# A change to a kernel

A Trainium2 kernel in raw Bass. Each change is traced through the code before it is run; then its result is given, and at the end why.

## The inputs

From the reference program:

~~~python
kernel_name = 'mk_seq_postln_d1_jaxref_r8_74b03e'
~~~

The reference program's inputs, by name, type and shape:

~~~text
L0_attn_x: float32 [8, 1024, 128]
L0_attn_Wq: float32 [128, 128]
L0_attn_bq: float32 [128]
L0_attn_Wk1: float32 [128, 128]
L0_attn_bk1: float32 [128]
L0_attn_Wk2: float32 [128, 128]
L0_attn_bk2: float32 [128]
L0_attn_Wv1: float32 [128, 128]
L0_attn_bv1: float32 [128]
L0_attn_Wv2: float32 [128, 128]
L0_attn_bv2: float32 [128]
L0_attn_g1: float32 [16]
L0_attn_g2: float32 [16]
L0_attn_g3: float32 [16]
L0_attn_g4: float32 [16]
L0_attn_ln_g: float32 [128]
L0_attn_ln_b: float32 [128]
L0_attn_Wo: float32 [128, 128]
L0_attn_bo: float32 [128]
L0_ffn_router_w: float32 [8, 128]
L0_ffn_router_b: float32 [8]
L0_ffn_w1: float32 [8, 128, 512]
L0_ffn_b1: float32 [8, 512]
L0_ffn_w2: float32 [8, 512, 128]
L0_ffn_b2: float32 [8, 128]
L0_ffn_gamma: float32 [128]
L0_ffn_beta: float32 [128]
~~~

## The kernel

This version passes the check below. Parts that the changes do not touch are left out, as marked.

~~~python
from contextlib import ExitStack
import concourse.bass as bass
from concourse import mybir
BATCHES, SEQ, C, HEADS, FF = 8, 1024, 128, 16, 512
HEAD = C // HEADS
EPS = 1e-5
TILE = 128
SEQ_TILES = SEQ // TILE
TILES = 4
GROUP = TILES * TILE
SEQ_GROUPS = SEQ // GROUP
GROUPS = BATCHES * SEQ_GROUPS
FCH = FF // 128
XW = C + 2
EARLY = 5
def build(nc, x, Wq, bq, Wk1, bk1, Wk2, bk2, Wv1, bv1, Wv2, bv2, g1, g2, g3, g4, ln_g, ln_b, Wo, bo,
          w1, b1, w2, b2, gamma, beta, out):
    f32 = mybir.dt.float32
    f32r = mybir.dt.float32r
    ALU = mybir.AluOpType
    ACT = mybir.ActivationFunctionType
    x_v = x.rearrange("b (p t) c -> b p t c", t=SEQ_TILES)
    out_v = out.rearrange("b (p t) c -> b p t c", t=SEQ_TILES)
    ctx = ExitStack()
    with ctx:
        def sb(name, shape, dt=f32):
            return ctx.enter_context(nc.sbuf_tensor(name, shape, dt))
        def bank(name):
            return ctx.enter_context(nc.psum_tensor(name, [128, 512], f32))
        def sem(name):
            return ctx.enter_context(nc.semaphore(name))
        ident = sb("ident", [128, 128])
        ones = sb("ones", [128, 128])
        center = sb("center", [128, 2, 128])
        spread64 = sb("spread64", [128, 128], f32r)
        head_mask = sb("head_mask", [128, 128])
        w_raw = sb("w_raw", [128, 6, 128])
        AqT = sb("AqT", [128, XW])
        A_kv = sb("A_kv", [128, 5, 128])
        WoT = sb("WoT", [128, 128])
        Wog = sb("Wog", [128, 128])
        bv_rows = sb("bv_rows", [128, 2, 128])
        nbv_rows = sb("nbv_rows", [128, 2, 128])
        vec_rows = sb("vec_rows", [9, 128])
        g_row = sb("g_row", [1, 4, HEADS])
        scale_row = sb("scale_row", [1, 128])
        cols = sb("cols", [128, 9])
        g_rows = sb("g_rows", [128, 4, HEADS])
        gmask = sb("gmask", [128, 4, 128])
        lnb_wide = sb("lnb_wide", [128, 128])
        bo_rows = sb("bo_rows", [128, 128])
        u_rows = sb("u_rows", [128, 128])
        w1_sb = sb("w1_sb", [128, FF])
        w1_hi = sb("w1_hi", [128, FF], f32r)
        w1_lo = sb("w1_lo", [128, FF], f32r)
        w2_sb = sb("w2_sb", [128, FCH, C])
        b2_rows = sb("b2_rows", [128, C])
        gamma_rows = sb("gamma_rows", [128, C])
        beta_rows = sb("beta_rows", [128, C])
        eps_col = sb("eps_col", [128, 1])
        warm = sb("warm", [128, 1])
        minus = sb("minus", [128, TILES])
        X = sb("X", [128, BATCHES, SEQ_TILES, XW])
# ... lines 64 to 73 left out
        PT_sb = sb("PT_sb", [128, XW])
        PQ_hi = sb("PQ_hi", [128, 512], f32r)
        PQ_lo = sb("PQ_lo", [128, 256], f32r)
        xT_hi = sb("xT_hi", [128, GROUP], f32r)
        xT_lo = sb("xT_lo", [128, GROUP], f32r)
        z_sq = sb("z_sq", [128, TILES, C])
        z_sum = sb("z_sum", [128, TILES])
# ... lines 81 to 91 left out
        hT = sb("hT", [128, FCH, GROUP])
        st3 = sb("st3", [128, TILES // 2, 6])
        std3 = sb("std3", [128, TILES])
        rstd3 = sb("rstd3", [128, TILES])
        y2n = sb("y2n", [128, TILES, C])
        y2g = sb("y2g", [128, TILES, C])
        y3 = [sb(f"y3{i}", [128, TILES, C]) for i in range(2)]
        st4 = sb("st4", [128, TILES // 2, 6])
        std4 = sb("std4", [128, TILES])
        rstd4 = sb("rstd4", [128, TILES])
        mr4 = sb("mr4", [128, TILES])
        nb4 = sb("nb4", [128, TILES])
        res = [sb(f"res{i}", [128, TILES, C]) for i in range(2)]
        turn_ps = bank("turn_ps")
        z_ps = [bank("z_ps0"), bank("z_ps1")]
        up_ps = [bank("up_ps0"), bank("up_ps1"), bank("up_ps2")]
        down_ps = bank("down_ps")
        prep_ps = bank("prep_ps")
        last_ps = [down_ps[:, 0:2 * C], prep_ps[:, 0:2 * C]]
        vec_ps = z_ps[0][:, 0:73]
        u_ps = z_ps[0][:, 128:256]
        zw_ps = z_ps[1][:, 0:128]
        kv_ps = z_ps[1][:, :].rearrange("p (j c) -> p j c", c=128)
        kv_loaded = sem("kv_loaded")
        bv_loaded = sem("bv_loaded")
        vec_loaded = sem("vec_loaded")
        vec_turned = sem("vec_turned")
        cols_ready = sem("cols_ready")
        bo_loaded = sem("bo_loaded")
        qo_loaded = sem("qo_loaded")
        ffn_rows = sem("ffn_rows")
        x_loaded = [sem(f"x_loaded{b}") for b in range(BATCHES)]
        res_free = [sem("res_free0"), sem("res_free1")]
        const_set = sem("const_set")
        consts = sem("consts")
        kv_turned = sem("kv_turned")
        o_turned = sem("o_turned")
        lnb_ready = sem("lnb_ready")
        WoT_ready = sem("WoT_ready")
        center_ready = sem("center_ready")
        A_ready = sem("A_ready")
        u_done = sem("u_done")
        zw_done = sem("zw_done")
        zw_ready = sem("zw_ready")
        nbv_ready = sem("nbv_ready")
        masks_ready = sem("masks_ready")
        AqT_ready = sem("AqT_ready")
# ... lines 139 to 150 left out
        PT_out = sem("PT_out")
        PQhi_out = sem("PQhi_out")
        xThi_out = sem("xThi_out")
        sq_out = sem("sq_out")
# ... lines 155 to 164 left out
        xTlo_out = sem("xTlo_out")
        PQlo_out = sem("PQlo_out")
        r1_out = sem("r1_out")
        y1_out = sem("y1_out")
# ... lines 169 to 198 left out
        def wait(eng, s, value):
            if isinstance(value, int) and value <= 0:
                return
            eng.wait_ge(s, value)
        def two(stats, k):
            return stats[:, :, k:6:3]
        def pairs(t, i):
            return t[:, 2 * i:2 * i + 2, :].rearrange("p t c -> p c t")
        def y1_tile(t):
            return z_ps[t // 2][:, t % 2 * 256 + C:t % 2 * 256 + 256]
        def y1_pairs(i):
            return z_ps[i][:, :].rearrange("p (t c) -> p c t", c=2 * C)[:, C:2 * C, :]
        def y2_tile(t):
            return down_ps[:, t * C:(t + 1) * C]
        def y2_pairs(i):
            return down_ps[:, 2 * i * C:(2 * i + 2) * C].rearrange("p (t c) -> p c t", c=C)
        def y2_last(h, t):
            return last_ps[h][:, t * C:(t + 1) * C]
        def row(v):
            return v.rearrange("(o c) -> o c", o=1)
        def spread(v):
            return v.rearrange("(o c) -> o c", o=1).to_broadcast([128, C])
        def gram_bank(b):
            return {1: up_ps[2], 2: up_ps[0], 3: up_ps[1], 4: up_ps[0]}.get(b, prep_ps)
        def ev_bank(b):
            return up_ps[2] if b == 1 else prep_ps
        def rows(t, n=TILES):
            return t.unsqueeze(1).to_broadcast([128, n, 128])
        def head_cols():
            return head_mask[:, :].rearrange("p (h j) -> p h j", j=HEAD).unsqueeze(1).to_broadcast([128, 4, HEADS, HEAD])
        def half_y3(eng, h):
            two_tiles, own = slice(2 * h, 2 * h + 2), (GROUPS - 1) % 2
            eng.wait_ge(end_y2n, h + 1)
            eng.tensor_tensor(y2g[:, two_tiles, :], y2n[:, two_tiles, :], rows(gamma_rows[:, :], 2), ALU.mult).then_inc(end_y2g[h], 1)
            eng.wait_ge(end_y2g[h], 1)
            eng.wait_ge(x1beta_out, GROUPS)
            eng.tensor_tensor(y3[own][:, two_tiles, :], y2g[:, two_tiles, :], x1beta[own][:, two_tiles, :], ALU.add).then_inc(end_y3[h], 1)
        def s_out(dve, b):
            wait(dve, EV_out, b + 1)
            wait(dve, s_done, b + 1)
            for j in range(2):
                last = dve.scalar_tensor_tensor(out=S_sb[:, j, :], in0=V_sb[:, 1 - j, :],
                                                scalar=cols[:, j:j + 1],
                                                in1=prep_ps[:, j * 128:(j + 1) * 128],
                                                op0=ALU.mult, op1=ALU.add)
            last.then_inc(S_out, 1)
# ... lines 245 to 260 left out
            eng.tensor_tensor(M_sb[:, :], M_half[:, :], S12g[:, 0, :], ALU.add).then_inc(M_out, 1)
        class Step:
            def __init__(self, n):
                self.n, self.s = n, n % 2
                def has(k):
                    return 0 <= n + k < GROUPS
                self.cur, self.prev, self.prev2 = has(0), has(-1), has(-2)
                self.last = n == GROUPS - 1
                self.nxt, self.nxt2 = has(1), has(2)
                self.prep = n == -1 or (n != 0 and n % 2 == 0 and has(2))
                self.ready = 1 if n == 0 else self.prepared() if self.prep and n != -1 else None
                self.gram = n % 2 == 1 and has(3) and self.seq(3) >= EARLY
            def prepared(self):
                return self.n + 2 if self.n < 0 else self.seq(2)
            def seq(self, k):
                return (self.n + k) // SEQ_GROUPS
        def run_steps(body):
            for n in range(-2, GROUPS):
                body(Step(n))
        VECTORS = 16 * (4 + 6)
        FFN_ROWS = 16 * 5
        block = ctx.enter_context(nc.Block())
        @block.sync
        def _(sp):
            def load_x(b):
                sp.dma_start(X[:, b, :, 0:C], x_v[b, :, :, :]).then_inc(x_loaded[b], 16)
            for g in range(SEQ_GROUPS):
                sp.sem_inc(res_free[g], 16)
            load_x(0)
            for i, w in enumerate((Wk1, Wk2)):
                sp.dma_start(w_raw[:, 2 + i, :], w[:, :]).then_inc(kv_loaded, 16)
            for i, v in enumerate((bk1, bk2, ln_g, ln_b, bq)):
                sp.dma_start(vec_rows[i:i + 1, :], row(v)).then_inc(vec_loaded, 16)
            for i, g in enumerate((g1, g3, g4, g2)):
                sp.dma_start(g_row[:, i, :], row(g)).then_inc(vec_loaded, 16)
            sp.dma_start(vec_rows[5:9, :], b1[0, :].rearrange("(k c) -> k c", c=128)).then_inc(vec_loaded, 16)
            for b in range(1, BATCHES):
                load_x(b)
            def store(b):
                for g in range(1 if b == BATCHES - 1 else SEQ_GROUPS):
                    wait(sp, res_out, b * SEQ_GROUPS + (g + 1))
                    sp.dma_start(out_v[b, :, g * TILES:(g + 1) * TILES, :], res[g][:, :, :]).then_inc(res_free[g], 16)
            for b in range(BATCHES):
                store(b)
            for h in range(2):
                t = TILES + 2 * h
                sp.wait_ge(end_res, h + 1)
                sp.dma_start(out_v[BATCHES - 1, :, t:t + 2, :], res[1][:, 2 * h:2 * h + 2, :]).then_inc(res_free[1], 16)
            sp.wait_ge(res_free[0], 16 * (BATCHES + 1))
            sp.wait_ge(res_free[1], 16 * (BATCHES + 2))
        @block.gpsimd
        def _(pool):
            pool.memset(ident[:, :], 0.0).then_inc(const_set, 1)
            pool.memset(head_mask[:, :], 1.0).then_inc(const_set, 1)
            pool.wait_ge(const_set, 1)
            pool.affine_select(out=ident[:, :], in_=ident[:, :], compare_op=ALU.not_equal, fill=1.0, base=0,
                               pattern=[[-1, 128]], channel_multiplier=1).then_inc(consts, 1)
            pool.memset(X[:, :, :, C:C + 1], 1.0)
            pool.memset(X[:, :, :, C + 1:XW], 0.0)
            pool.memset(ones[:, :], 1.0)
            pool.memset(center[:, 0, :], -1.0 / C)
            pool.memset(eps_col[:, :], EPS)
            pool.memset(minus[:, :], -1.0)
            pool.memset(scale_row[:, :], 1.0 / (SEQ * SEQ))
            pool.memset(AqT[:, C + 1:XW], 0.0).then_inc(consts, 1)
            pool.wait_ge(const_set, 2)
            blocks = head_mask[:, :].rearrange("p (h j) -> p h j", j=HEAD)
            pool.affine_select(out=blocks, in_=blocks, compare_op=ALU.is_ge, fill=0.0, base=0,
                               pattern=[[-HEAD, HEADS], [0, HEAD]], channel_multiplier=1).then_inc(const_set, 1)
            pool.wait_ge(const_set, 3)
            pool.affine_select(out=blocks, in_=blocks, compare_op=ALU.is_ge, fill=0.0, base=HEAD - 1,
                               pattern=[[HEAD, HEADS], [0, HEAD]], channel_multiplier=-1).then_inc(const_set, 1)
            for i, w in enumerate((Wo, Wq)):
                pool.dma_start(w_raw[:, 4 + i, :], w[:, :]).then_inc(qo_loaded, 16)
            for dst, v in ((b2_rows, b2[0, :]), (beta_rows, beta), (gamma_rows, gamma)):
                pool.dma_start(dst[:, :], spread(v)).then_inc(ffn_rows, 16)
            pool.dma_start(w1_sb[:, :], w1[0, :, :]).then_inc(ffn_rows, 16)
            pool.dma_start(w2_sb[:, :, :], w2[0, :, :].rearrange("(k p) c -> p k c", p=128)).then_inc(ffn_rows, 16)
            pool.wait_ge(const_set, 4)
            pool.wait_ge(cols_ready, 1)
            pool.tensor_tensor(gmask[:, :, :].rearrange("p i (h j) -> p i h j", j=HEAD),
                               g_rows[:, :, :].unsqueeze(3).to_broadcast([128, 4, HEADS, HEAD]),
                               head_cols(), ALU.mult).then_inc(masks_ready, 1)
            def result_bias(m):
                wait(pool, r4_out, m + 1)
                wait(pool, res_out, m)
                pool.tensor_tensor(mr4[:, :].rearrange("p (i t) -> p i t", t=2), two(st4, 1),
                                   rstd4[:, :].rearrange("p (i t) -> p i t", t=2), ALU.mult).then_inc(mr4_out, 1)
                wait(pool, mr4_out, m + 1)
                pool.tensor_tensor(nb4[:, :], mr4[:, :], minus[:, :], ALU.mult).then_inc(nb4_out, 1)
            def body(st):
                n, s = st.n, st.s
                if st.prep and st.n >= 0:
                    prepare(pool, st.prepared())
                    if st.prev2:
                        result_bias(n - 2)
                if st.prev and not st.last:
                    wait(pool, y2n_out, n)
                    pool.tensor_tensor(y2g[:, :, :], y2n[:, :, :], rows(gamma_rows[:, :]), ALU.mult).then_inc(y2g_out, 1)
                    wait(pool, y2g_out, n)
                    wait(pool, x1beta_out, n)
                    wait(pool, res_out, n - 2)
                    pool.tensor_tensor(y3[(s - 1) % 2][:, :, :], y2g[:, :, :], x1beta[(s - 1) % 2][:, :, :], ALU.add).then_inc(y3_out, 1)
                if st.prev2 and not st.prep:
                    result_bias(n - 2)
                if st.nxt2:
                    m = n + 2
                    b, g = st.seq(2), s
                    pool.wait_ge(x_loaded[b], 16)
                    if st.n == -2:
                        pool.wait_ge(u_ready, 1)
                    wait(pool, y1_out, m - 1)
                    pool.tensor_tensor(xu[s % 2][:, :, :], X[:, b, g * TILES:(g + 1) * TILES, 0:C],
                                       rows(u_rows[:, :]), ALU.add).then_inc(xu_out, 1)
                if st.n == -1:
                    prepare(pool, 1)
                if st.nxt:
                    m = n + 1
                    wait(pool, x1_out, m + 1)
                    if st.n == -1:
                        pool.wait_ge(ffn_rows, FFN_ROWS)
                    wait(pool, y2_out, m - 1)
                    pool.tensor_tensor(x1b2[(s + 1) % 2][:, :, :], x1[:, :, :], rows(b2_rows[:, :]), ALU.add).then_inc(x1b2_out, 1)
                    wait(pool, y3_out, m - 1)
                    pool.tensor_tensor(x1beta[(s + 1) % 2][:, :, :], x1[:, :, :], rows(beta_rows[:, :]), ALU.add).then_inc(x1beta_out, 1)
            run_steps(body)
            half_y3(pool, 0)
        @block.scalar
        def _(act):
            for i, w in enumerate((Wv1, Wv2)):
                act.dma_start(w_raw[:, i, :], w[:, :]).then_inc(kv_loaded, 16)
            for i, v in enumerate((bv1, bv2)):
                act.dma_start(bv_rows[:, i, :], spread(v)).then_inc(bv_loaded, 16)
            act.dma_start(bo_rows[:, :], spread(bo)).then_inc(bo_loaded, 16)
            act.wait_ge(consts, 2)
            act.activation(warm[:, :], eps_col[:, :], ACT.Sqrt)
            act.activation(spread64[:, :], ones[:, :], ACT.Copy, scale=1.0 / 64)
            def less_bv():
                act.wait_ge(bv_loaded, 16 * 2)
                act.activation(nbv_rows[:, 0, :], bv_rows[:, 1, :], ACT.Copy, scale=float(SEQ))
                act.activation(nbv_rows[:, 1, :], bv_rows[:, 0, :], ACT.Copy, scale=float(SEQ)).then_inc(nbv_ready, 1)
            def output_weights():
                act.wait_ge(consts, 2)
                act.wait_ge(cols_ready, 1)
                act.activation(lnb_wide[:, :], ones[:, :], ACT.Copy, scale=cols[:, 3:4]).then_inc(lnb_ready, 1)
                act.wait_ge(o_turned, 1)
                act.activation(WoT[:, :], down_ps[:, 0:128], ACT.Copy).then_inc(WoT_ready, 1)
                act.activation(Wog[:, :], down_ps[:, 0:128], ACT.Copy, scale=cols[:, 2:3]).then_inc(WoT_ready, 1)
                act.wait_ge(zw_done, 1)
                act.activation(center[:, 1, :], zw_ps, ACT.Copy).then_inc(zw_ready, 1)
            def std(src, dst, done, scale):
                act.activation(dst[:, :], src, ACT.Sqrt, bias=eps_col[:, :], scale=scale).then_inc(done, 1)
            def squares(m):
                wait(act, r1_out, m)
                for t in range(TILES):
                    if t % 2 == 0:
                        wait(act, z_done, m * 2 + (t // 2 + 1))
                    act.activation(z_sq[:, t, :], z_ps[t // 2][:, t % 2 * 256:t % 2 * 256 + C], ACT.Square,
                                   accum_out=z_sum[:, t:t + 1]).then_inc(sq_out, 1)
                wait(act, sq_out, m * TILES + TILES)
                std(z_sum[:, :], std1, std1_out, 1.0 / C)
            def PT_copy(b):
                wait(act, pt_done, b + 1)
                wait(act, p_done, b)
                act.activation(PT_sb[:, :], prep_ps[:, 0:XW], ACT.Copy).then_inc(PT_out, 1)
            def PQ_upper(b):
                wait(act, p_done, b + 1)
                wait(act, z_done, b * (SEQ_GROUPS * 2))
                act.activation(PQ_hi[:, :], prep_ps[:, :], ACT.Copy).then_inc(PQhi_out, 1)
            def result(m, buf, q):
                wait(act, nb4_out, m + 1)
                wait(act, res_free[buf], 16 * (q + 1))
                for t in range(TILES):
                    last = act.activation(res[buf][:, t, :], y3[buf][:, t, :], ACT.Identity,
                                          scale=rstd4[:, t:t + 1], bias=nb4[:, t:t + 1])
                last.then_inc(res_out, 1)
            def xT_upper(m):
                wait(act, xT_done, m + 1)
                wait(act, z_done, m * 2)
                wait(act, xTlo_out, m)
                act.activation(xT_hi[:, :], turn_ps[:, :], ACT.Copy).then_inc(xThi_out, 1)
            def gram_out(b):
                wait(act, gram_done, b + 1)
                act.activation(G_sb[:, b, :], gram_bank(b)[:, 0:XW], ACT.Copy).then_inc(G_out, 1)
            def relu(st, k):
                n = st.n
                wait(act, up_done, n * FCH + (k + 1))
                act.activation(hT[:, k, :], up_ps[k % len(up_ps)][:, :], ACT.Relu, bias=cols[:, 5 + k:6 + k]).then_inc(relu_out, 1)
            def body(st):
                n, s = st.n, st.s
                if st.n == -2:
                    gram_out(0)
                    less_bv()
                    xT_upper(0)
                    output_weights()
                    gram_out(1)
                if st.prev:
                    wait(act, st3_out, n)
                    std(two(st3, 2), std3, std3_out, 1.0 / C)
                if st.nxt:
                    squares(n + 1)
                if st.cur:
                    if st.n == 0:
                        act.wait_ge(ffn_rows, FFN_ROWS)
                    relu(st, 0)
                    relu(st, 1)
                    relu(st, 2)
                    relu(st, 3)
                if st.prev2:
                    wait(act, st4_out, n - 1)
                    std(two(st4, 2), std4, std4_out, 1.0 / C)
                if st.n == -1:
                    xT_upper(1)
                    gram_out(2)
                    gram_out(3)
                if st.nxt:
                    wait(act, st2_out, n + 2)
                    wait(act, r2_out, n + 1)
                    std(two(st2, 2), std2, std2_out, 1.0 / C)
                if st.nxt2 and st.n >= 0:
                    xT_upper(n + 2)
                if st.prep:
                    PT_copy(st.prepared())
                if st.ready is not None:
                    PQ_upper(st.ready)
                if st.prev2:
                    result(n - 2, s % 2, st.seq(-2))
                if st.nxt:
                    m = n + 1
                    wait(act, x1T_done, m + 1)
                    wait(act, up_done, m * FCH)
                    wait(act, x1lo_out, m)
                    act.activation(x1T_hi[:, :], turn_ps[:, :], ACT.Copy).then_inc(x1hi_out, 1)
                if st.n == -1:
                    gram_out(4)
                if st.gram:
                    gram_out(st.seq(3))
            run_steps(body)
            def half_std(stats, dst, h, ready, done):
                act.wait_ge(ready, h + 1)
                act.activation(dst[:, 2 * h:2 * h + 2], stats[:, h, 2:6:3], ACT.Sqrt,
                               bias=eps_col[:, :], scale=1.0 / C).then_inc(done, 1)
            half_std(st3, std3, 0, end_st3, end_std3)
            act.wait_ge(st4_out, GROUPS - 1)
            std(two(st4, 2), std4, std4_out, 1.0 / C)
            half_std(st3, std3, 1, end_st3, end_std3)
            result(GROUPS - 2, GROUPS % 2, BATCHES - 1)
            half_std(st4, std4, 0, end_st4, end_std4)
            half_std(st4, std4, 1, end_st4, end_std4)
        @block.vector
        def _(dve):
            dve.wait_ge(consts, 2)
            dve.tensor_tensor(center[:, 0, :], center[:, 0, :], ident[:, :], ALU.add).then_inc(center_ready, 1)
            dve.wait_ge(kv_turned, 1)
            dve.tensor_tensor(A_kv[:, 0:2, :], kv_ps[:, 0:2, :], rows(ident[:, :], 2), ALU.add)
            dve.tensor_tensor(A_kv[:, 2, :], kv_ps[:, 0, :], ident[:, :], ALU.add)
            dve.tensor_tensor(A_kv[:, 3:5, :], kv_ps[:, 2:4, :], rows(ident[:, :], 2), ALU.add).then_inc(A_ready, 1)
            dve.wait_ge(vec_turned, 1)
            dve.tensor_copy(g_rows[:, :, :].rearrange("p i h -> p (i h)"), vec_ps[:, 9:73])
            dve.tensor_copy(cols[:, :], vec_ps[:, 0:9]).then_inc(cols_ready, 1)
            def factors():
                dve.wait_ge(cols_ready, 1)
                dve.tensor_copy(AqT[:, C:C + 1], cols[:, 4:5])
                dve.wait_ge(qo_loaded, 16 * 2)
                dve.tensor_tensor(AqT[:, 0:C], w_raw[:, 5, :], ident[:, :], ALU.add).then_inc(AqT_ready, 1)
            def u_row():
                dve.wait_ge(u_done, 1)
                dve.wait_ge(bo_loaded, 16)
                dve.tensor_tensor(u_rows[:, :], u_ps, bo_rows[:, :], ALU.add).then_inc(u_ready, 1)
            def stats(of_pair, st, done):
                for i in range(TILES // 2):
                    last = dve.bn_stats(st[:, i, :], of_pair(i))
                last.then_inc(done, 1)
            def normalize(dst, of_tile, st, rstd, done):
                for t in range(TILES):
                    last = dve.tensor_scalar(dst[:, t, :], of_tile(t), st[:, t // 2, 3 * (t % 2) + 1:3 * (t % 2) + 2],
                                             rstd[:, t:t + 1], ALU.subtract, ALU.mult)
                last.then_inc(done, 1)
            def split_w1():
                dve.wait_ge(ffn_rows, FFN_ROWS)
                dve.tensor_copy(w1_hi[:, :], w1_sb[:, :]).then_inc(w1_split, 1)
                dve.wait_ge(w1_split, 1)
                dve.tensor_tensor(w1_lo[:, :], w1_sb[:, :], w1_hi[:, :].bitcast(f32), ALU.subtract).then_inc(w1_split, 1)
            def xT_rest(m):
                wait(dve, xThi_out, m + 1)
                dve.tensor_tensor(xT_lo[:, :], turn_ps[:, :], xT_hi[:, :].bitcast(f32), ALU.subtract).then_inc(xTlo_out, 1)
            def PQ_rest(b):
                wait(dve, PQhi_out, b + 1)
                dve.tensor_tensor(PQ_lo[:, :], prep_ps[:, 0:256], PQ_hi[:, 0:256].bitcast(f32), ALU.subtract)
                dve.tensor_tensor(PQ_hi[64:128, 256:512], prep_ps[64:128, 256:512],
                                  PQ_hi[64:128, 256:512].bitcast(f32), ALU.subtract).then_inc(PQlo_out, 1)
            def y3_stats(m, buf):
                wait(dve, y3_out, m + 1)
                wait(dve, mr4_out, m)
                stats(lambda i: pairs(y3[buf], i), st4, st4_out)
            def result_factors(m):
                wait(dve, std4_out, m + 1)
                wait(dve, res_out, m)
                dve.reciprocal(rstd4[:, :], std4[:, :]).then_inc(r4_out, 1)
            def result_bias_here(m):
                dve.wait_ge(r4_out, m + 1)
                dve.scalar_tensor_tensor(out=nb4[:, :].rearrange("p (i t) -> p i t", t=2), in0=two(st4, 1), scalar=-1.0,
                                         in1=rstd4[:, :].rearrange("p (i t) -> p i t", t=2),
                                         op0=ALU.mult, op1=ALU.mult).then_inc(nb4_out, 1)
            def add_y2(n, s):
                wait(dve, down_done, n + 1)
                wait(dve, x1b2_out, n + 1)
                dve.tensor_tensor(down_ps[:, :].rearrange("p (t c) -> p t c", c=C), down_ps[:, :].rearrange("p (t c) -> p t c", c=C),
                                  x1b2[s % 2][:, :, :], ALU.add).then_inc(y2_out, 1)
            def body(st):
# ... lines 571 to 643 left out
                if st.nxt:
                    m = n + 1
                    wait(dve, x1hi_out, m + 1)
                    wait(dve, up_done, m * FCH)
                    dve.tensor_tensor(x1T_lo[:, :], turn_ps[:, :], x1T_hi[:, :].bitcast(f32), ALU.subtract).then_inc(x1lo_out, 1)
                if st.cur and not st.nxt2 and not st.last:
                    add_y2(n, s)
# ... lines 651 to 656 left out
            def half_y2(h):
                dve.wait_ge(down_done, GROUPS + h)
                dve.wait_ge(x1b2_out, GROUPS)
                own_ps = last_ps[h].rearrange("p (t c) -> p t c", c=C)
                dve.tensor_tensor(own_ps, own_ps,
                                  x1b2[own][:, half[h], :], ALU.add).then_inc(end_y2, 1)
                dve.wait_ge(end_y2, h + 1)
                dve.bn_stats(st3[:, h, :], last_ps[h].rearrange("p (t c) -> p c t", c=C)).then_inc(end_st3, 1)
            def half_y2n(h):
                dve.wait_ge(end_std3, h + 1)
                dve.reciprocal(rstd3[:, half[h]], std3[:, half[h]]).then_inc(end_r3, 1)
                dve.wait_ge(end_r3, h + 1)
                half_normalize(y2n, lambda t: y2_last(h, t % 2), st3, rstd3, h, end_y2n)
            def half_normalize(dst, of_tile, st, rstd, h, done):
                for t in range(2 * h, 2 * h + 2):
                    last = dve.tensor_scalar(dst[:, t, :], of_tile(t), st[:, h, 3 * (t % 2) + 1:3 * (t % 2) + 2],
                                             rstd[:, t:t + 1], ALU.subtract, ALU.mult)
                last.then_inc(done, 1)
            def half_st4(h):
                dve.wait_ge(end_y3[h], 1)
                dve.wait_ge(nb4_out, GROUPS - 1)
                dve.bn_stats(st4[:, h, :], pairs(y3[own], h)).then_inc(end_st4, 1)
            def half_res(h):
                dve.wait_ge(end_std4, h + 1)
                dve.wait_ge(res_out, GROUPS - 1)
                dve.reciprocal(rstd4[:, half[h]], std4[:, half[h]]).then_inc(end_r4, 1)
                dve.wait_ge(end_r4, h + 1)
                dve.wait_ge(res_free[own], 16 * BATCHES)
                half_normalize(res[own], lambda t: y3[own][:, t, :], st4, rstd4, h, end_res)
# ... lines 686 to 695 left out
            half_res(0)
            half_res(1)
        @block.tensor
        def _(pe):
            def mm(o, lhsT, rhs, start=True, stop=True):
                return pe.matmul(o, lhsT, rhs, start=start, stop=stop)
            def keep_warm(times):
                for _ in range(times):
                    mm(down_ps[:, 0:128], ident[:, :], ident[:, :])
            def turn_kv():
                pe.wait_ge(kv_loaded, 16 * 4)
                for i in range(4):
                    last = pe.transpose(kv_ps[:, i, :], w_raw[:, i, :], ident[:, :])
                last.then_inc(kv_turned, 1)
            def turn_o():
                pe.wait_ge(qo_loaded, 16 * 2)
                pe.transpose(down_ps[:, 0:128], w_raw[:, 4, :], ident[:, :]).then_inc(o_turned, 1)
            def turn_vectors():
                pe.wait_ge(vec_loaded, VECTORS)
                pe.transpose(vec_ps[:, 0:9], vec_rows[:, :], ident[0:9, 0:9])
                mm(vec_ps[:, 9:73], scale_row[:, :], g_row[:, :, :].rearrange("p i h -> p (i h)")).then_inc(vec_turned, 1)
            def output_rows():
                pe.wait_ge(lnb_ready, 1)
                pe.wait_ge(WoT_ready, 2)
                mm(u_ps, lnb_wide[:, :], WoT[:, :]).then_inc(u_done, 1)
                pe.wait_ge(center_ready, 1)
                mm(zw_ps, center[:, 0, :], Wog[:, :]).then_inc(zw_done, 1)
            def gram(b, tiles):
                pe.wait_ge(x_loaded[b], 16)
                if b == 4:
                    pe.wait_ge(G_out, 3)
                if b >= EARLY:
                    pe.wait_ge(PQlo_out, b)
                for t in tiles:
                    last = mm(gram_bank(b)[:, 0:XW], X[:, b, t, 0:C], X[:, b, t, :],
                              start=(t == 0), stop=(t == SEQ_TILES - 1))
                if tiles[-1] == SEQ_TILES - 1:
                    last.then_inc(gram_done, 1)
            def up(n, k):
                if n == 0:
                    pe.wait_ge(w1_split, 2)
                    pe.wait_ge(G_out, EARLY)
                wait(pe, x1hi_out, n + 1)
                if k >= len(up_ps):
                    wait(pe, relu_out, n * FCH + (k - len(up_ps) + 1))
                part = slice(k * 128, (k + 1) * 128)
                mm(up_ps[k % len(up_ps)][:, :], w1_hi[:, part], x1T_hi[:, :], start=True, stop=False)
                mm(up_ps[k % len(up_ps)][:, :], w1_lo[:, part], x1T_hi[:, :], start=False, stop=False)
                wait(pe, x1lo_out, n + 1)
                mm(up_ps[k % len(up_ps)][:, :], w1_hi[:, part], x1T_lo[:, :], start=False, stop=True).then_inc(up_done, 1)
            def gram_av(b):
                wait(pe, G_out, b + 1)
                mm(ev_bank(b)[:, 0:256], G_sb[:, b, 0:C], A_kv[:, 0:2, :].rearrange("p j c -> p (j c)"))
                mm(ev_bank(b)[:, 256:512], G_sb[:, b, C:C + 1].to_broadcast([128, 128]),
                   A_kv[:, 1:3, :].rearrange("p j c -> p (j c)")).then_inc(ev_done, 1)
            def attention_matrix(b):
                wait(pe, M_out, (b + 1) * 2)
                pe.wait_ge(AqT_ready, 1)
                mm(prep_ps[:, 0:XW], M_sb[:, :], AqT[:, :], start=True, stop=False)
                mm(prep_ps[:, C:C + 1], S12g[:, 1, :], ones[:, 0:1], start=False, stop=True).then_inc(pt_done, 1)
            def centered(b):
                if b == 0:
                    pe.wait_ge(zw_ready, 1)
                wait(pe, PT_out, b + 1)
                both = center[:, :, :].rearrange("p j c -> p (j c)")
                mm(prep_ps[:, 0:256], PT_sb[:, 0:C], both)
                mm(prep_ps[:, 256:512], PT_sb[:, C:C + 1].to_broadcast([128, 128]), both).then_inc(p_done, 1)
            def ak_e(b):
                wait(pe, EV_out, b + 1)
                for j in range(2):
                    last = mm(prep_ps[:, j * 128:(j + 1) * 128], A_kv[:, 3 + j, :], E_sb[:, j, :])
                last.then_inc(s_done, 1)
            def turn_x1(m, more):
                wait(pe, x1_out, m + 1)
                wait(pe, xTlo_out, m + 2 if more else m + 1)
                for t in range(TILES):
                    last = pe.transpose(turn_ps[:, t * TILE:(t + 1) * TILE], x1[:, t, :], ident[:, :])
                last.then_inc(x1T_done, 1)
            def product(m, b, middle=None):
                wait(pe, PQlo_out, b + 1)
                wait(pe, x1_out, m)
                wait(pe, xTlo_out, m + 1)
                for t in range(TILES):
                    o = z_ps[t // 2][:, t % 2 * 256:t % 2 * 256 + 256]
                    part = slice(t * TILE, (t + 1) * TILE)
                    mm(o, spread64[:, :], PQ_hi[:, 256:512], start=True, stop=False)
                    mm(o, xT_hi[:, part], PQ_hi[:, 0:256], start=False, stop=False)
                    mm(o, xT_hi[:, part], PQ_lo[:, :], start=False, stop=False)
                    last = mm(o, xT_lo[:, part], PQ_hi[:, 0:256], start=False, stop=True)
                    if t % 2 == 1:
                        last.then_inc(z_done, 1)
                    if t == 1 and middle is not None:
                        middle()
            def turn_x(m):
                b, g = m // SEQ_GROUPS, m % SEQ_GROUPS
                pe.wait_ge(x_loaded[b], 16)
                wait(pe, x1lo_out, m - 1)
                for t in range(TILES):
                    last = pe.transpose(turn_ps[:, t * TILE:(t + 1) * TILE], X[:, b, g * TILES + t, 0:C], ident[:, :])
                last.then_inc(xT_done, 1)
            def body(st):
                n, s = st.n, st.s
                if st.n == -2:
                    pe.wait_ge(consts, 1)
                    keep_warm(12)
                    pe.wait_ge(consts, 2)
                    gram(0, range(0, 4))
                    turn_kv()
                    gram(0, range(4, SEQ_TILES))
                    turn_vectors()
                    pe.wait_ge(A_ready, 1)
                    gram_av(0)
                    turn_x(0)
                    turn_o()
                    ak_e(0)
                    output_rows()
                    gram(1, range(SEQ_TILES))
                    attention_matrix(0)
                    centered(0)
                    return
                if st.n == -1:
                    gram_av(1)
                    gram(2, range(0, 3))
                    product(0, 0, lambda: ak_e(1))
                    turn_x(1)
                    gram(2, range(3, SEQ_TILES))
                    gram(3, range(SEQ_TILES))
                    attention_matrix(1)
                    gram(4, range(0, 4))
                    centered(1)
                    turn_x1(0, True)
                    gram(4, range(4, SEQ_TILES))
                    return
                if st.nxt:
# ... lines 830 to 840 left out
                if st.cur:
                    wait(pe, y2n_out, n)
                    for t in range(TILES):
                        to = last_ps[t // 2][:, t % 2 * C:(t % 2 + 1) * C] if st.last else down_ps[:, t * C:(t + 1) * C]
                        if t == 3 and st.nxt and not st.nxt2:
                            turn_x1(n + 1, False)
                        if t == 2 and st.prep:
                            attention_matrix(st.prepared())
                        for k in range(FCH):
                            if t == 2 and k == 2 and st.prep:
                                centered(st.prepared())
                            if t == 0:
                                wait(pe, relu_out, n * FCH + (k + 1))
                            last = mm(to, hT[:, k, t * TILE:(t + 1) * TILE], w2_sb[:, k, :],
                                      start=(k == 0), stop=(k == FCH - 1))
                        if t == 1 and st.last:
                            last.then_inc(down_done, 1)
                    last.then_inc(down_done, 1)
                if st.gram:
                    gram(st.seq(3), range(0, SEQ_TILES // 2))
                    turn_x1(n + 1, True)
                    gram(st.seq(3), range(SEQ_TILES // 2, SEQ_TILES))
                elif st.nxt and st.nxt2:
                    turn_x1(n + 1, True)
            run_steps(body)
_ATTN = ['x', 'Wq', 'bq', 'Wk1', 'bk1', 'Wk2', 'bk2', 'Wv1', 'bv1', 'Wv2', 'bv2', 'g1', 'g2', 'g3', 'g4',
         'ln_g', 'ln_b', 'Wo', 'bo']
_FFN = ['w1', 'b1', 'w2', 'b2', 'gamma', 'beta']
_INS = ['L0_attn_' + n for n in _ATTN] + ['L0_ffn_' + n for n in _FFN]
def kernel(**inputs):
# ... lines 871 to 873 left out
    from concourse.bass_utils import run_bass_kernel_spmd as _run
    nc = _bacc.Bacc("TRN2", target_bir_lowering=False, num_devices=1)
    arrays, args = {}, []
    for name in _INS:
        a = _np.ascontiguousarray(inputs[name])
        arrays[f"in_{name}"] = a
        args.append(nc.dram_tensor(f"in_{name}", a.shape, _mybir.dt.from_np(a.dtype), kind="ExternalInput").ap())
    out = nc.dram_tensor("out_0", (BATCHES, SEQ, C), _mybir.dt.float32, kind="ExternalOutput").ap()
# ... lines 882 to 885 left out
~~~

## The check

Each version is built for the chip and then run in the instruction-level simulator with its race detector on. The run must end, and the outputs must be finite and agree with the reference within bounds. A version can fail by a data race, a semaphore race, a deadlock, NaN or inf, wrong values, a read of memory that it has not written, or a refusal by the build. The simulator fills memory that was never written with NaN and refuses most reads of bytes that still belong to an earlier tile.

## Change 1, to the kernel above

~~~diff
--- before.py
+++ after.py
@@ -41,7 +41,8 @@
         Wog = sb("Wog", [128, 128])
         bv_rows = sb("bv_rows", [128, 2, 128])
         nbv_rows = sb("nbv_rows", [128, 2, 128])
-        vec_rows = sb("vec_rows", [9, 128])
+        vec_rows = sb("vec_rows", [3, 128])
+        late_rows = sb("late_rows", [6, 128])
         g_row = sb("g_row", [1, 4, HEADS])
         scale_row = sb("scale_row", [1, 128])
         cols = sb("cols", [128, 9])
@@ -108,7 +109,8 @@
         down_ps = bank("down_ps")
         prep_ps = bank("prep_ps")
         last_ps = [down_ps[:, 0:2 * C], prep_ps[:, 0:2 * C]]
-        vec_ps = z_ps[0][:, 0:73]
+        vec_ps = z_ps[0][:, 0:67]
+        late_ps = z_ps[1][:, 128:134]
         u_ps = z_ps[0][:, 128:256]
         zw_ps = z_ps[1][:, 0:128]
         kv_ps = z_ps[1][:, :].rearrange("p (j c) -> p j c", c=128)
@@ -116,6 +118,11 @@
         bv_loaded = sem("bv_loaded")
         vec_loaded = sem("vec_loaded")
         vec_turned = sem("vec_turned")
+        late_loaded = sem("late_loaded")
+        late_turned = sem("late_turned")
+        late_ready = sem("late_ready")
+        PQrow_out = sem("PQrow_out")
+        PQfix_out = sem("PQfix_out")
         cols_ready = sem("cols_ready")
         bo_loaded = sem("bo_loaded")
         qo_loaded = sem("qo_loaded")
@@ -277,7 +284,8 @@
         def run_steps(body):
             for n in range(-2, GROUPS):
                 body(Step(n))
-        VECTORS = 16 * (4 + 6)
+        VECTORS = 16 * (4 + 3)
+        LATE_VECTORS = 16 * 3
         FFN_ROWS = 16 * 5
         block = ctx.enter_context(nc.Block())
         @block.sync
@@ -289,11 +297,6 @@
             load_x(0)
             for i, w in enumerate((Wk1, Wk2)):
                 sp.dma_start(w_raw[:, 2 + i, :], w[:, :]).then_inc(kv_loaded, 16)
-            for i, v in enumerate((bk1, bk2, ln_g, ln_b, bq)):
-                sp.dma_start(vec_rows[i:i + 1, :], row(v)).then_inc(vec_loaded, 16)
-            for i, g in enumerate((g1, g3, g4, g2)):
-                sp.dma_start(g_row[:, i, :], row(g)).then_inc(vec_loaded, 16)
-            sp.dma_start(vec_rows[5:9, :], b1[0, :].rearrange("(k c) -> k c", c=128)).then_inc(vec_loaded, 16)
             for b in range(1, BATCHES):
                 load_x(b)
             def store(b):
@@ -332,6 +335,10 @@
                                pattern=[[HEAD, HEADS], [0, HEAD]], channel_multiplier=-1).then_inc(const_set, 1)
             for i, w in enumerate((Wo, Wq)):
                 pool.dma_start(w_raw[:, 4 + i, :], w[:, :]).then_inc(qo_loaded, 16)
+            for i, v in enumerate((ln_g, ln_b)):
+                pool.dma_start(late_rows[i:i + 1, :], row(v)).then_inc(late_loaded, 16)
+            pool.dma_start(late_rows[2:6, :], b1[0, :].rearrange("(k c) -> k c", c=128)).then_inc(late_loaded, 16)
+            pool.dma_start(bo_rows[:, :], spread(bo)).then_inc(bo_loaded, 16)
             for dst, v in ((b2_rows, b2[0, :]), (beta_rows, beta), (gamma_rows, gamma)):
                 pool.dma_start(dst[:, :], spread(v)).then_inc(ffn_rows, 16)
             pool.dma_start(w1_sb[:, :], w1[0, :, :]).then_inc(ffn_rows, 16)
@@ -389,9 +396,12 @@
         def _(act):
             for i, w in enumerate((Wv1, Wv2)):
                 act.dma_start(w_raw[:, i, :], w[:, :]).then_inc(kv_loaded, 16)
+            for i, v in enumerate((bk1, bk2, bq)):
+                act.dma_start(vec_rows[i:i + 1, :], row(v)).then_inc(vec_loaded, 16)
+            for i, g in enumerate((g1, g3, g4, g2)):
+                act.dma_start(g_row[:, i, :], row(g)).then_inc(vec_loaded, 16)
             for i, v in enumerate((bv1, bv2)):
                 act.dma_start(bv_rows[:, i, :], spread(v)).then_inc(bv_loaded, 16)
-            act.dma_start(bo_rows[:, :], spread(bo)).then_inc(bo_loaded, 16)
             act.wait_ge(consts, 2)
             act.activation(warm[:, :], eps_col[:, :], ACT.Sqrt)
             act.activation(spread64[:, :], ones[:, :], ACT.Copy, scale=1.0 / 64)
@@ -401,11 +411,11 @@
                 act.activation(nbv_rows[:, 1, :], bv_rows[:, 0, :], ACT.Copy, scale=float(SEQ)).then_inc(nbv_ready, 1)
             def output_weights():
                 act.wait_ge(consts, 2)
-                act.wait_ge(cols_ready, 1)
-                act.activation(lnb_wide[:, :], ones[:, :], ACT.Copy, scale=cols[:, 3:4]).then_inc(lnb_ready, 1)
+                act.wait_ge(late_ready, 1)
+                act.activation(lnb_wide[:, :], ones[:, :], ACT.Copy, scale=cols[:, 4:5]).then_inc(lnb_ready, 1)
                 act.wait_ge(o_turned, 1)
                 act.activation(WoT[:, :], down_ps[:, 0:128], ACT.Copy).then_inc(WoT_ready, 1)
-                act.activation(Wog[:, :], down_ps[:, 0:128], ACT.Copy, scale=cols[:, 2:3]).then_inc(WoT_ready, 1)
+                act.activation(Wog[:, :], down_ps[:, 0:128], ACT.Copy, scale=cols[:, 3:4]).then_inc(WoT_ready, 1)
                 act.wait_ge(zw_done, 1)
                 act.activation(center[:, 1, :], zw_ps, ACT.Copy).then_inc(zw_ready, 1)
             def std(src, dst, done, scale):
@@ -426,7 +436,8 @@
             def PQ_upper(b):
                 wait(act, p_done, b + 1)
                 wait(act, z_done, b * (SEQ_GROUPS * 2))
-                act.activation(PQ_hi[:, :], prep_ps[:, :], ACT.Copy).then_inc(PQhi_out, 1)
+                act.activation(PQ_hi[:, 0:256], prep_ps[:, 0:256], ACT.Copy).then_inc(PQhi_out, 1)
+                act.activation(PQ_hi[:, 256:512], prep_ps[:, 256:512], ACT.Copy).then_inc(PQrow_out, 1)
             def result(m, buf, q):
                 wait(act, nb4_out, m + 1)
                 wait(act, res_free[buf], 16 * (q + 1))
@@ -516,11 +527,13 @@
             dve.tensor_tensor(A_kv[:, 2, :], kv_ps[:, 0, :], ident[:, :], ALU.add)
             dve.tensor_tensor(A_kv[:, 3:5, :], kv_ps[:, 2:4, :], rows(ident[:, :], 2), ALU.add).then_inc(A_ready, 1)
             dve.wait_ge(vec_turned, 1)
-            dve.tensor_copy(g_rows[:, :, :].rearrange("p i h -> p (i h)"), vec_ps[:, 9:73])
-            dve.tensor_copy(cols[:, :], vec_ps[:, 0:9]).then_inc(cols_ready, 1)
+            dve.tensor_copy(g_rows[:, :, :].rearrange("p i h -> p (i h)"), vec_ps[:, 3:67])
+            dve.tensor_copy(cols[:, 0:3], vec_ps[:, 0:3]).then_inc(cols_ready, 1)
             def factors():
                 dve.wait_ge(cols_ready, 1)
-                dve.tensor_copy(AqT[:, C:C + 1], cols[:, 4:5])
+                dve.tensor_copy(AqT[:, C:C + 1], cols[:, 2:3])
+                dve.wait_ge(late_turned, 1)
+                dve.tensor_copy(cols[:, 3:9], late_ps).then_inc(late_ready, 1)
                 dve.wait_ge(qo_loaded, 16 * 2)
                 dve.tensor_tensor(AqT[:, 0:C], w_raw[:, 5, :], ident[:, :], ALU.add).then_inc(AqT_ready, 1)
             def u_row():
@@ -546,9 +559,10 @@
                 dve.tensor_tensor(xT_lo[:, :], turn_ps[:, :], xT_hi[:, :].bitcast(f32), ALU.subtract).then_inc(xTlo_out, 1)
             def PQ_rest(b):
                 wait(dve, PQhi_out, b + 1)
-                dve.tensor_tensor(PQ_lo[:, :], prep_ps[:, 0:256], PQ_hi[:, 0:256].bitcast(f32), ALU.subtract)
+                dve.tensor_tensor(PQ_lo[:, :], prep_ps[:, 0:256], PQ_hi[:, 0:256].bitcast(f32), ALU.subtract).then_inc(PQlo_out, 1)
+                wait(dve, PQrow_out, b + 1)
                 dve.tensor_tensor(PQ_hi[64:128, 256:512], prep_ps[64:128, 256:512],
-                                  PQ_hi[64:128, 256:512].bitcast(f32), ALU.subtract).then_inc(PQlo_out, 1)
+                                  PQ_hi[64:128, 256:512].bitcast(f32), ALU.subtract).then_inc(PQfix_out, 1)
             def y3_stats(m, buf):
                 wait(dve, y3_out, m + 1)
                 wait(dve, mr4_out, m)
@@ -712,8 +726,11 @@
                 pe.transpose(down_ps[:, 0:128], w_raw[:, 4, :], ident[:, :]).then_inc(o_turned, 1)
             def turn_vectors():
                 pe.wait_ge(vec_loaded, VECTORS)
-                pe.transpose(vec_ps[:, 0:9], vec_rows[:, :], ident[0:9, 0:9])
-                mm(vec_ps[:, 9:73], scale_row[:, :], g_row[:, :, :].rearrange("p i h -> p (i h)")).then_inc(vec_turned, 1)
+                pe.transpose(vec_ps[:, 0:3], vec_rows[:, :], ident[0:3, 0:3])
+                mm(vec_ps[:, 3:67], scale_row[:, :], g_row[:, :, :].rearrange("p i h -> p (i h)")).then_inc(vec_turned, 1)
+            def turn_late():
+                pe.wait_ge(late_loaded, LATE_VECTORS)
+                pe.transpose(late_ps, late_rows[:, :], ident[0:6, 0:6]).then_inc(late_turned, 1)
             def output_rows():
                 pe.wait_ge(lnb_ready, 1)
                 pe.wait_ge(WoT_ready, 2)
@@ -725,7 +742,7 @@
                 if b == 4:
                     pe.wait_ge(G_out, 3)
                 if b >= EARLY:
-                    pe.wait_ge(PQlo_out, b)
+                    pe.wait_ge(PQfix_out, b)
                 for t in tiles:
                     last = mm(gram_bank(b)[:, 0:XW], X[:, b, t, 0:C], X[:, b, t, :],
                               start=(t == 0), stop=(t == SEQ_TILES - 1))
@@ -772,16 +789,18 @@
                     last = pe.transpose(turn_ps[:, t * TILE:(t + 1) * TILE], x1[:, t, :], ident[:, :])
                 last.then_inc(x1T_done, 1)
             def product(m, b, middle=None):
-                wait(pe, PQlo_out, b + 1)
+                wait(pe, PQhi_out, b + 1)
                 wait(pe, x1_out, m)
                 wait(pe, xTlo_out, m + 1)
                 for t in range(TILES):
                     o = z_ps[t // 2][:, t % 2 * 256:t % 2 * 256 + 256]
                     part = slice(t * TILE, (t + 1) * TILE)
-                    mm(o, spread64[:, :], PQ_hi[:, 256:512], start=True, stop=False)
-                    mm(o, xT_hi[:, part], PQ_hi[:, 0:256], start=False, stop=False)
+                    mm(o, xT_hi[:, part], PQ_hi[:, 0:256], start=True, stop=False)
+                    mm(o, xT_lo[:, part], PQ_hi[:, 0:256], start=False, stop=False)
+                    wait(pe, PQlo_out, b + 1)
                     mm(o, xT_hi[:, part], PQ_lo[:, :], start=False, stop=False)
-                    last = mm(o, xT_lo[:, part], PQ_hi[:, 0:256], start=False, stop=True)
+                    wait(pe, PQfix_out, b + 1)
+                    last = mm(o, spread64[:, :], PQ_hi[:, 256:512], start=False, stop=True)
                     if t % 2 == 1:
                         last.then_inc(z_done, 1)
                     if t == 1 and middle is not None:
@@ -797,7 +816,7 @@
                 n, s = st.n, st.s
                 if st.n == -2:
                     pe.wait_ge(consts, 1)
-                    keep_warm(12)
+                    keep_warm(10)
                     pe.wait_ge(consts, 2)
                     gram(0, range(0, 4))
                     turn_kv()
@@ -807,6 +826,7 @@
                     gram_av(0)
                     turn_x(0)
                     turn_o()
+                    turn_late()
                     ak_e(0)
                     output_rows()
                     gram(1, range(SEQ_TILES))
~~~

### Trace

1. The hunks, in order.
- SBUF: `vec_rows` shrinks to [3,128]; `late_rows` [6,128] is new.
- PSUM views: `vec_ps` becomes `z_ps[0][:, 0:67]`; `late_ps = z_ps[1][:, 128:134]` is new.
- Five new semaphores: `late_loaded`, `late_turned`, `late_ready`, `PQrow_out`, `PQfix_out`.
- `VECTORS` = 112, `LATE_VECTORS` = 48.
- Sync loses ten `vec_loaded` DMAs.
- Pool gains three `late_loaded` DMAs and the `bo_rows` DMA.
- ScalarE gains seven `vec_loaded` DMAs and loses the `bo_rows` DMA.
- `output_weights` waits on `late_ready` and uses `cols` 4 and 3.
- `PQ_upper` becomes two copies, raising `PQhi_out` and then `PQrow_out`.
- VectorE preamble and `factors`: new column ranges, and a copy of `late_ps` into `cols[:, 3:9]`.
- `PQ_rest`: `PQlo_out` moves to the first subtract; the second waits on `PQrow_out` and raises `PQfix_out`.
- `turn_vectors` is narrowed; `turn_late` is new.
- `gram` for b ≥ 5 waits on `PQfix_out`.
- `product` is reordered, with three staged waits.
- `keep_warm(10)`; `turn_late()` is called after `turn_o()`.

2. DMA counts. `vec_loaded` gets 3 + 4 DMAs of 16 = 112 = `VECTORS`. `late_loaded` gets 2 + 1 DMAs = 48 = `LATE_VECTORS`. `bo_loaded` still gets one DMA, and `u_row` waits for 16. Each wait is for the full total, so no partial count meets it. The removed sync block held no waits. No dtype is cast in any moved DMA.

3. Column layout. `vec_rows` holds bk1, bk2, bq, so `cols` 0, 1, 2 are those. `late_rows` holds ln_g, ln_b and four rows of b1, so `cols` 3 = ln_g, 4 = ln_b, 5..8 = b1. `s_out` reads 0 and 1, `AqT[:, C]` reads 2 (bq), `lnb_wide` reads 4 (ln_b), `Wog` reads 3 (ln_g), and `relu` reads `5 + k`. All match. The transposes give [128,3] from [3,128] with `ident[0:3, 0:3]`, and [128,6] from [6,128] with `ident[0:6, 0:6]`. The g matmul gives 4 × 16 = 64 columns = 3:67.

4. Is `cols[:, 3:9]` written before its readers? ScalarE runs `act.wait_ge(late_ready, 1)` in step n = −2, before `lnb_wide` and `Wog`. The first `relu` is at n = 0 on the same queue, after that wait. `late_ready` is attached to the writing copy itself.

5. `late_ps` overlaps `kv_ps[:, 1, :]`, columns 128:256 of `z_ps[1]`. Could `turn_late` overwrite data that VectorE still reads? The reads are the three `A_kv` adds, and the last one raises `A_ready`. TensorE passes `pe.wait_ge(A_ready, 1)` before `gram_av(0)`, which precedes `turn_late()`. That wait closes it.

6. The next write into that bank is `mm(zw_ps, ...)` in `output_rows`. It follows `pe.wait_ge(lnb_ready, 1)`, which follows `late_ready`, which follows VectorE's read of `late_ps`. ScalarE's read of `zw_ps` comes after `zw_done`. The bank is used strictly in turn.

7. Deadlock in the preamble? TensorE reaches `turn_late()` after `gram_av(0)`, `turn_x(0)` and `turn_o()`. These wait on `A_ready`, `G_out` ≥ 1, `x_loaded[0]` and `qo_loaded`, none of which depends on `factors`. The pool's late DMAs are issued before its `cols_ready` wait. ScalarE's `late_ready` wait needs `factors` to run. Its call site is in the VectorE `body`, which is left out. The printed lines show no cycle.

8. `PQ_upper` and `PQ_rest` for b = 0. ScalarE waits `p_done` ≥ 1, then issues:
- copy A: `act.activation(PQ_hi[:, 0:256], prep_ps[:, 0:256], ACT.Copy).then_inc(PQhi_out, 1)`
- copy B: `act.activation(PQ_hi[:, 256:512], prep_ps[:, 256:512], ACT.Copy).then_inc(PQrow_out, 1)`

Copy B has no wait in front of it. VectorE passes `wait(dve, PQhi_out, 1)` once A completes and issues `dve.tensor_tensor(PQ_lo[:, :], prep_ps[:, 0:256], ...)`. Is that read ordered against copy B? `PQhi_out` is raised by A only. `wait(dve, PQrow_out, b + 1)` stands after the subtract, and ScalarE does not wait on `PQlo_out` before B. Nothing orders the two.

9. Do they share a bank? `prep_ps` is `bank("prep_ps")`, [128,512] fp32: 2048 bytes per partition, exactly one bank. The subtract reads bytes 0..1023 and copy B reads bytes 1024..2047, both on partitions 0..127, so all four quadrants are shared. The Trainium skill's page "PSUM — Partial Sum Buffer" states that two different engines on one bank and quadrant at once raise a collision error. It states this also for a ScalarE read against a VectorE read, and also for disjoint columns, and that colliding readers mostly get wrong data. In the passing version, `PQhi_out` came from the single copy of all 512 columns, so ScalarE had left the bank before VectorE began. The split removes that ordering. Both accesses start on the completion of A, so they are unordered for every b from 0 to 7, first at b = 0, where `PQ_upper(0)` runs in step n = −2 or −1.

10. Resolving that step number. `prep` is true for n = −1, but `ready` is None there because of `n != -1`. At n = 0 `ready` = 1, and at n = 2, 4, ..., 12 it is `seq(2)` = 2..7. At n = −2, `n != 0 and n % 2 == 0 and has(2)` holds, so `prep` is true, `prepared()` = 0 and `ready` = 0. So `PQ_upper(0)` runs in step n = −2. The call to `PQ_rest` is left out, but its first line waits for copy A alone.

11. The second subtract reads `prep_ps[64:128, 256:512]` and rewrites `PQ_hi[64:128, 256:512]` after `PQrow_out` ≥ b + 1. ScalarE has finished with both by then.

12. `product`. Matmuls 1 and 2 read `PQ_hi[:, 0:256]` after `PQhi_out` ≥ b + 1 and `xT_lo` after `xTlo_out`. Matmul 3 reads `PQ_lo` after `PQlo_out`. Matmul 4 reads `PQ_hi[:, 256:512]` after `PQfix_out`. `start=True` is on the first matmul and `stop=True` on the last. For t = 1, the start clears the bank's bits only after t = 0's group is complete, since matmuls complete in program order. All four share one output range, so the sum is unchanged apart from rounding order.

13. Later writes to `prep_ps`. In step −1, `ak_e(1)` is `middle` at t = 1, after the `PQfix_out` ≥ 1 wait at t = 0. `gram_av(1)` uses `up_ps[2]`. `gram(b)` for b = 5, 6, 7 waits `PQfix_out` ≥ b, raised by the last reader of the bank. The overwrite of `PQ_hi` for the next b waits `z_done` ≥ 4b, raised by matmul 4, which follows `PQfix_out`. Each new semaphore has one producer and counts b + 1 per sequence. The TensorE lines for `st.nxt` are left out.

14. `keep_warm(10)` only rewrites `down_ps[:, 0:128]` fewer times before `turn_o`. SBUF grows by 512 bytes per partition, and no PSUM bank is added.

15. Weighing. Counts, columns, the `late_ps` hand-over and the staged waits in `product` all close on printed lines. One fault stays open: ScalarE's copy B and VectorE's first subtract in `PQ_rest` access the `prep_ps` bank with no ordering, on every schedule, from b = 0. The uncertainty is whether a read against a read of disjoint columns is reported. If it is not, the version would pass. The forecast is a PSUM bank conflict.

Verdict before the run: it fails with a data race (chance of passing: 27 in 100).

### Result

The version failed with a data race.

~~~text
PsumBankConflict: PSUM bank conflict (core 0): DVE READ(prep_ps) and the earlier Activation READ(prep_ps) both use PSUM bank 7, partitions 0-31, and nothing orders them: the earlier instruction is Activation instruction #25 and engine DVE is only synchronized with Activation instructions through #24.
Prior Instruction I-542 : ACT Activation out=[dt.float32r@PQ_hi_set+256:[[512, 128], [1, 256]]] in=[dt.float32@prep_ps_set+256:[[512, 128], [1, 256]], 0, 1, 0] func=ActivationFunctionType.Copy  update:S[PQrow_out]++1
Current Instruction I-1247 : DVE TensorTensor wait:S[PQhi_out]>=1 out=[dt.float32r@PQ_lo_set:[[256, 128], [1, 256]]] in=[dt.float32@prep_ps_set:[[512, 128], [1, 256]], dt.float32@PQ_hi_set:[[512, 128], [1, 256]]] op=AluOpType.subtract  update:S[PQlo_out]++1
~~~

## Trying a fix

Steps 8 and 9 found it: I-542 is copy B, and the DVE subtract I-1247 waits only for `PQhi_out`, so it knows Activation through #24, not #25, on bank 7. The subtract needs `PQrow_out`. `product(0, 0)` also lost its `PQlo_out` gate after `u_row`, likely needed for `u_ps`.

~~~diff
--- before.py
+++ after.py
@@ -560,6 +560,6 @@
             def PQ_rest(b):
                 wait(dve, PQhi_out, b + 1)
+                wait(dve, PQrow_out, b + 1)
                 dve.tensor_tensor(PQ_lo[:, :], prep_ps[:, 0:256], PQ_hi[:, 0:256].bitcast(f32), ALU.subtract).then_inc(PQlo_out, 1)
-                wait(dve, PQrow_out, b + 1)
                 dve.tensor_tensor(PQ_hi[64:128, 256:512], prep_ps[64:128, 256:512],
                                   PQ_hi[64:128, 256:512].bitcast(f32), ALU.subtract).then_inc(PQfix_out, 1)
@@ -790,4 +790,6 @@
                 last.then_inc(x1T_done, 1)
             def product(m, b, middle=None):
+                if m == 0:
+                    pe.wait_ge(u_ready, 1)
                 wait(pe, PQhi_out, b + 1)
                 wait(pe, x1_out, m)
~~~

Both VectorE subtracts now follow copy B, so ScalarE has left `prep_ps`; TensorE still starts `product` on `PQhi_out`. Both counts remain b + 1. The `u_ready` wait orders the read of `u_ps` before `z_ps[0]` is overwritten, and any correct order already needs that, so a deadlock is unlikely. The left-out VectorE and TensorE lines, which may have leaned on the old `PQlo_out`, remain the risk. A pass is likely. Chance of passing: 85 in 100.

The patched version passed the check.

The run confirms that `PQ_rest` no longer conflicts with `PQ_upper`; the patched version was not run on a chip. The patch cures the fault and gives up the overlap of the first subtract with copy B. "Lost its `PQlo_out` gate" holds for the first two matmuls only: the gate moved in front of the third. That `u_row` stood before it was a guess at left-out lines, so the `u_ready` hunk, never run alone, is not proven necessary.

## Why change 1 failed

The rule comes from the Trainium skill's page "PSUM — Partial Sum Buffer": two engines on one bank and quadrant at once collide, even when both read and the columns are disjoint. In the original kernel one copy of all 512 columns raised `PQhi_out`, so ScalarE had left the bank before either subtract.

A chip would be harmed wherever the two reads overlap, since the page reports an error status and mostly wrong read data.

The trace in hindsight. Steps 8 and 9 decided it. Step 9's "step n = −2 or −1" was loose; step 10 fixed it at −2, and the wait value of 1 in the message agrees with b = 0. Two sentences are too wide, though neither changes the outcome. Step 9's "Both accesses start on the completion of A" holds for the subtract only, since copy B waits for nothing and merely follows A on ScalarE's queue. Step 13's "Each new semaphore has one producer and counts b + 1 per sequence" does not hold for `late_loaded`, raised by three DMAs, nor for `late_turned` and `late_ready`, each raised once.

The message settles step 15's doubt: a read against a read of disjoint columns is reported. Steps 7, 10 and 13 rested partly on left-out lines (the calls of `factors` and `PQ_rest`, TensorE's `st.nxt` lines). The patched version keeps `late_ps`, `PQfix_out` and the staged waits in `product`, so those doubts close for it in the simulator. The trace did not ask whether the earlier start of `product(0, 0)` leaves VectorE's read of `u_ps` in `z_ps[0]` ordered. The `u_ready` wait orders it.

To carry over. When a PSUM evacuation is split so that a semaphore fires after the first part, check whether another engine released by that semaphore touches the same bank and quadrant while the later part is still unordered against it; disjoint columns and read-only access do not make that safe.
